# One-hot construction for the kept table: the broadcast lookup indices and where VectorE reads them

A Trainium2 kernel in raw Bass, reviewed for correctness before it was run.

## The reference

~~~python
import numpy as np
import jax
import jax.numpy as jnp
def _softmax(x, axis=-1):
    return jax.nn.softmax(x, axis=axis)
def _gelu(x):
    return jax.nn.gelu(x, approximate=True)
def _silu(x):
    return jax.nn.silu(x)
def _sigmoid(x):
    return jax.nn.sigmoid(x)
def _layernorm(x, axis=-1, eps=1e-05):
    m = jnp.mean(x, axis=axis, keepdims=True)
    v = jnp.var(x, axis=axis, keepdims=True)
    return (x - m) / jnp.sqrt(v + eps)
def _scatter_add(tgt, idx, src, axis=0):
    return tgt.at[idx].add(src)
def _segment_sum(src, seg, n):
    return jax.ops.segment_sum(src, seg, n)
kernel_name = 'mk_rec_standalone_d1_rec_r8_07e430'
def setup_inputs(seed: int=0):
    np.random.seed(seed)
    _w = jnp.asarray
    def _rec_inputs():
        import jax
        import jax.numpy as jnp
        _rk = jax.random.key(seed)
        r_dense_x = -0.00142785 + 1.00275 * jax.random.normal(jax.random.fold_in(_rk, 1), (2048, 13), jnp.float32)
        r_sparse_idx = jax.random.randint(jax.random.fold_in(_rk, 2), (2048, 26, 4), 0, 12500, jnp.int32)
        return (r_dense_x, r_sparse_idx)
    r_dense_x, r_sparse_idx = _rec_inputs()
    def _L0_rec_setup():
        import jax, jax.numpy as jnp
        import numpy as np
        B, T, L = (512, 26, 4)
        N_ROWS, M = (12500, 64)
        LN_BOT = [13, 512, 256, 64]
        LN_TOP = [415, 512, 256, 1]
        def _mlp_params(key, ln):
            Ws, bs = ([], [])
            for i in range(len(ln) - 1):
                n, m = (ln[i], ln[i + 1])
                key, k1, k2 = jax.random.split(key, 3)
                Ws.append(jax.random.normal(k1, (m, n), jnp.float32) * np.sqrt(2.0 / (m + n)))
                bs.append(jax.random.normal(k2, (m,), jnp.float32) * np.sqrt(1.0 / m))
            return (Ws, bs)
        def _dlrm_forward(dense_x, sparse_idx, emb_tables, bot, top):
            x = dense_x
            for W, b in bot:
                x = jax.nn.relu(x @ W.T + b)
            E = jax.vmap(lambda tab, ix: tab[ix].sum(axis=1), in_axes=(0, 1), out_axes=1)(emb_tables, sparse_idx)
            Tcat = jnp.concatenate([x[:, None, :], E], axis=1)
            Z = jnp.einsum('bim,bjm->bij', Tcat, Tcat)
            li, lj = np.tril_indices(T + 1, k=-1)
            Zflat = Z[:, li, lj]
            R = jnp.concatenate([x, Zflat], axis=1)
            h = R
            for i, (W, b) in enumerate(top):
                h = h @ W.T + b
                h = jax.nn.sigmoid(h) if i == len(top) - 1 else jax.nn.relu(h)
            return h
        key = jax.random.key(seed)
        k_dense, k_idx, k_emb, k_bot, k_top = jax.random.split(key, 5)
        dense_x = jax.random.normal(k_dense, (B, LN_BOT[0]), jnp.float32)
        sparse_idx = jax.random.randint(k_idx, (B, T, L), 0, N_ROWS, jnp.int64 if jax.config.jax_enable_x64 else jnp.int32)
        bound = np.sqrt(1.0 / N_ROWS)
        emb_tables = jax.random.uniform(k_emb, (T, N_ROWS, M), jnp.float32, -bound, bound)
        bw, bb = _mlp_params(k_bot, LN_BOT)
        tw, tb = _mlp_params(k_top, LN_TOP)
        return {'dense_x': dense_x, 'sparse_idx': sparse_idx, 'emb_tables': emb_tables, 'bot_W0': bw[0], 'bot_b0': bb[0], 'bot_W1': bw[1], 'bot_b1': bb[1], 'bot_W2': bw[2], 'bot_b2': bb[2], 'top_W0': tw[0], 'top_b0': tb[0], 'top_W1': tw[1], 'top_b1': tb[1], 'top_W2': tw[2], 'top_b2': tb[2]}
    _L0_rec_all = _L0_rec_setup()
    _L0_rec_in = {k: v for k, v in _L0_rec_all.items() if k in ('emb_tables', 'bot_W0', 'bot_b0', 'bot_W1', 'bot_b1', 'bot_W2', 'bot_b2', 'top_W0', 'top_b0', 'top_W1', 'top_b1', 'top_W2', 'top_b2')}
    del _L0_rec_all
    return {'r_dense_x': r_dense_x, 'r_sparse_idx': r_sparse_idx, 'L0_rec_emb_tables': _L0_rec_in['emb_tables'], 'L0_rec_bot_W0': _L0_rec_in['bot_W0'], 'L0_rec_bot_b0': _L0_rec_in['bot_b0'], 'L0_rec_bot_W1': _L0_rec_in['bot_W1'], 'L0_rec_bot_b1': _L0_rec_in['bot_b1'], 'L0_rec_bot_W2': _L0_rec_in['bot_W2'], 'L0_rec_bot_b2': _L0_rec_in['bot_b2'], 'L0_rec_top_W0': _L0_rec_in['top_W0'], 'L0_rec_top_b0': _L0_rec_in['top_b0'], 'L0_rec_top_W1': _L0_rec_in['top_W1'], 'L0_rec_top_b1': _L0_rec_in['top_b1'], 'L0_rec_top_W2': _L0_rec_in['top_W2'], 'L0_rec_top_b2': _L0_rec_in['top_b2']}
def reference(r_dense_x, r_sparse_idx, L0_rec_emb_tables, L0_rec_bot_W0, L0_rec_bot_b0, L0_rec_bot_W1, L0_rec_bot_b1, L0_rec_bot_W2, L0_rec_bot_b2, L0_rec_top_W0, L0_rec_top_b0, L0_rec_top_W1, L0_rec_top_b1, L0_rec_top_W2, L0_rec_top_b2):
    import jax
    import jax.numpy as jnp
    def _L0_rec_ref(dense_x, sparse_idx, emb_tables, bot_W0, bot_b0, bot_W1, bot_b1, bot_W2, bot_b2, top_W0, top_b0, top_W1, top_b1, top_W2, top_b2):
        import jax, jax.numpy as jnp
        import numpy as np
        B, T, L = (512, 26, 4)
        N_ROWS, M = (12500, 64)
        LN_BOT = [13, 512, 256, 64]
        LN_TOP = [415, 512, 256, 1]
        def _mlp_params(key, ln):
            Ws, bs = ([], [])
            for i in range(len(ln) - 1):
                n, m = (ln[i], ln[i + 1])
                key, k1, k2 = jax.random.split(key, 3)
                Ws.append(jax.random.normal(k1, (m, n), jnp.float32) * np.sqrt(2.0 / (m + n)))
                bs.append(jax.random.normal(k2, (m,), jnp.float32) * np.sqrt(1.0 / m))
            return (Ws, bs)
        def _dlrm_forward(dense_x, sparse_idx, emb_tables, bot, top):
            x = dense_x
            for W, b in bot:
                x = jax.nn.relu(x @ W.T + b)
            E = jax.vmap(lambda tab, ix: tab[ix].sum(axis=1), in_axes=(0, 1), out_axes=1)(emb_tables, sparse_idx)
            Tcat = jnp.concatenate([x[:, None, :], E], axis=1)
            Z = jnp.einsum('bim,bjm->bij', Tcat, Tcat)
            li, lj = np.tril_indices(T + 1, k=-1)
            Zflat = Z[:, li, lj]
            R = jnp.concatenate([x, Zflat], axis=1)
            h = R
            for i, (W, b) in enumerate(top):
                h = h @ W.T + b
                h = jax.nn.sigmoid(h) if i == len(top) - 1 else jax.nn.relu(h)
            return h
        bot = [(bot_W0, bot_b0), (bot_W1, bot_b1), (bot_W2, bot_b2)]
        top = [(top_W0, top_b0), (top_W1, top_b1), (top_W2, top_b2)]
        return _dlrm_forward(dense_x, sparse_idx, emb_tables, bot, top)
    y = _L0_rec_ref(r_dense_x, r_sparse_idx, L0_rec_emb_tables, L0_rec_bot_W0, L0_rec_bot_b0, L0_rec_bot_W1, L0_rec_bot_b1, L0_rec_bot_W2, L0_rec_bot_b2, L0_rec_top_W0, L0_rec_top_b0, L0_rec_top_W1, L0_rec_top_b1, L0_rec_top_W2, L0_rec_top_b2)
    return y
_drawn_inputs = setup_inputs
def setup_inputs(seed=0):
    import zlib
    import numpy as np
    out = dict(_drawn_inputs(seed))
    spreads = {}
    factors = {'r_dense_x': 8.0,
     'L0_rec_emb_tables': 8.0,
     'L0_rec_bot_W0': 8.0,
     'L0_rec_bot_b0': 8.0,
     'L0_rec_bot_W1': 6.254,
     'L0_rec_bot_b1': 8.0,
     'L0_rec_bot_W2': 8.0,
     'L0_rec_bot_b2': 28.516,
     'L0_rec_top_W0': 7.646,
     'L0_rec_top_b0': 200.0,
     'L0_rec_top_W1': 4.886,
     'L0_rec_top_b1': 200.0,
     'L0_rec_top_W2': 5.464}
    for name, (base, spread) in spreads.items():
        noise = np.random.default_rng([zlib.crc32(name.encode()), seed]).standard_normal(out[name].shape)
        drawn = base * np.exp(spread * noise) if base else spread * noise
        out[name] = jnp.asarray(drawn.astype(out[name].dtype))
    for name, factor in factors.items():
        out[name] = (out[name] * factor).astype(out[name].dtype)
    return out
~~~

## The kernel before

This version passed the check below.

~~~python
from contextlib import ExitStack
import concourse.bass as bass
from concourse import mybir
F32 = mybir.dt.float32
BF16 = mybir.dt.bfloat16
I32 = mybir.dt.int32
ALU = mybir.AluOpType
ACT = mybir.ActivationFunctionType
AX = mybir.AxisListType
P = 128
Q = 32
ACT_SAMPLES, DVE_SAMPLES = (0, 1), (2, 3)
def dlrm_kernel(nc, dense, sparse_idx, emb, bw0, bb0, bw1, bb1, bw2, bb2, tw0x, tw0z, tb0, tw1, tb1, tw2, tb2, out):
    dense_in, groups, lanes = dense.shape
    samples, tables, lookups = sparse_idx.shape
    rows_per_table = emb.shape[1]
    dim = emb.shape[2]
    assert lanes == P and groups * lanes == samples
    vectors = tables + 1
    assert 2 * dim == P and vectors <= Q
    h1, h2 = bw0.shape[1], bw1.shape[2]
    t1, t2 = tw0x.shape[1], tw1.shape[2]
    kb1, kb2, kt1, kt2 = h1 // P, h2 // P, t1 // P, t2 // P
    assert kb1 == kt1 == 4 and kb2 == kt2 == 2
    column_sets = -(-vectors // 4)
    all_sets = range(column_sets)
    first_sets, last_sets = range(0, 4), range(4, column_sets)
    fetched_tables = tables - 1
    kept = tables - 1
    pairs = -(-fetched_tables // 2)
    assert fetched_tables == 2 * pairs - 1 and pairs == 13
    quads = [range(0, 4), range(4, 8), range(8, 12), range(12, 13)]
    ids_a, ids_b = 7, pairs - 7
    turns = 8
    fours = lanes // turns // 4
    chunk_rows = 125
    chunks = rows_per_table // chunk_rows
    assert chunk_rows * chunks == rows_per_table
    batch = 5
    batches = chunks // batch
    ring = 5
    early = ring
    assert batches == 4 * ring
    pieces = 4
    piece = chunks // pieces
    emb_rows = emb.rearrange("t r d -> (t r) d")
    kept_rows = emb[kept].rearrange("(p c) d -> p c d", c=chunks)
    idx_by_lane = sparse_idx.rearrange("(p g) t l -> p (g t l)", g=groups)
    per_group = tables * lookups
    with ExitStack() as ctx:
        def sb(name, shape, dt=F32):
            return ctx.enter_context(nc.sbuf_tensor(name, shape, dt))
        def ps(name, shape):
            return ctx.enter_context(nc.psum_tensor(name, shape, F32))
        def sem(name):
            return ctx.enter_context(nc.semaphore(name))
        raw_idx = sb("raw_idx", [P, groups * per_group], I32)
        row_ids = sb("row_ids", [P, tables, lookups], I32)
        base_int = sb("base_int", [P, tables, lookups], I32)
        table_base = sb("table_base", [P, tables, lookups])
        fetched = sb("fetched", [P, pairs, 2, lookups, dim])
        sums = sb("sums", [P, pairs, 2, dim])
        identity = sb("identity", [P, P])
        ones = sb("ones", [P, P])
        zeros = sb("zeros", [P, P], BF16)
        vec = sb("vec", [dim + 1, lanes, Q])
        z = sb("z", [P, column_sets, lanes])
        raw_piece = sb("raw_piece", [chunk_rows, 2, piece, dim])
        high_mid = sb("high_mid", [chunk_rows, chunks, 2 * dim], BF16)
        low = sb("low", [chunk_rows, chunks, dim], BF16)
        row_int = sb("row_int", [chunk_rows, chunks], I32)
        row_of = sb("row_of", [chunk_rows, chunks])
        onehot = sb("onehot", [chunk_rows, ring * batch, lookups * lanes], BF16)
        spread = sb("spread", [P, lookups, lanes])
        mid_sums = sb("mid_sums", [dim, lookups, lanes])
        part_sums = sb("part_sums", [dim, 3, lanes])
        high_mid_sum = sb("high_mid_sum", [dim, lanes])
        dense_sb = sb("dense_sb", [dense_in + 1, groups * lanes])
        bw0_sb = sb("bw0_sb", [dense_in + 1, h1])
        bw1_sb = sb("bw1_sb", [P, kb1, h2])
        bb1_sb = sb("bb1_sb", [P, kb2])
        bw2_sb = sb("bw2_sb", [P, kb2, dim])
        bb2_sb = sb("bb2_sb", [dim, 1])
        bh1 = sb("bh1", [P, kb1, lanes])
        bh2 = sb("bh2", [P, kb2, lanes])
        tw0x_sb = sb("tw0x_sb", [dim + 1, t1])
        tw0z_sb = sb("tw0z_sb", [P, column_sets, t1])
        tw1_sb = sb("tw1_sb", [P, kt1, t2])
        tb1_sb = sb("tb1_sb", [P, kt2])
        tw2_sb = sb("tw2_sb", [P, kt2, 1])
        tb2_sb = sb("tb2_sb", [1, 1])
        th1 = sb("th1", [P, kt1, lanes])
        th2 = sb("th2", [P, kt2, lanes])
        y = sb("y", [1, lanes, groups])
        pair_ps = ps("pair_ps", [P, 4, lanes])
        z_ps = [ps(f"z_ps{i}", [P, fours, P]) for i in range(2)]
        index_ps = ps("index_ps", [P, lookups, lanes])
        high_mid_ps = ps("high_mid_ps", [P, lookups, lanes])
        low_ps = ps("low_ps", [P, lookups, lanes])
        first_ps = ps("first_ps", [P, kt1, lanes])
        rest_ps = ps("rest_ps", [P, 4, lanes])
        idx_first = sem("idx_first")
        idx_rest = sem("idx_rest")
        bot_loaded = sem("bot_loaded")
        top_loaded = sem("top_loaded")
        base_made = sem("base_made")
        rows_made = sem("rows_made")
        identity_made = sem("identity_made")
        consts_set = sem("consts_set")
        ids_ready = sem("ids_ready")
        gathered = [sem(f"gathered{k}") for k in range(pairs)]
        reduced = sem("reduced")
        quad_done = sem("quad_done")
        quad_copied = sem("quad_copied")
        bot1_done = sem("bot1_done")
        bot1_relu = sem("bot1_relu")
        bot2_done = sem("bot2_done")
        bot2_relu = sem("bot2_relu")
        bot3_done = sem("bot3_done")
        x_ready = sem("x_ready")
        z_done = sem("z_done")
        z_copied_act = sem("z_copied_act")
        z_copied_dve = sem("z_copied_dve")
        top1_done = sem("top1_done")
        top1_relu = sem("top1_relu")
        top2_done = sem("top2_done")
        top2_relu = sem("top2_relu")
        top3_done = sem("top3_done")
        y_ready = sem("y_ready")
        piece_in = [sem(f"piece_in{i}") for i in range(2)]
        high_made = sem("high_made")
        rest_made = sem("rest_made")
        mid_made = sem("mid_made")
        low_made = sem("low_made")
        spread_made = sem("spread_made")
        index_done = sem("index_done")
        onehot_made = sem("onehot_made")
        onehot_used = sem("onehot_used")
        mid_copied = sem("mid_copied")
        parts_summed = sem("parts_summed")
        high_mid_added = sem("high_mid_added")
        kept_ready = sem("kept_ready")
        stored = sem("stored")
        block = ctx.enter_context(nc.Block())
        def z_from(turn, r, q, sets):
            columns = slice(r * Q + 4 * sets[0] + q, r * Q + 4 * sets[-1] + 4, 4)
            return z_ps[turn % 2][r * Q:(r + 1) * Q, :, columns].rearrange("p n j -> p j n")
        def z_to(turn, r, q, sets):
            return z[q * Q:(q + 1) * Q, sets[0]:sets[-1] + 1, turn * 4 * fours + r:(turn + 1) * 4 * fours:4]
        @block.sync
        def _(sp):
            sp.dma_start(raw_idx[:, 0:per_group], idx_by_lane[:, 0:per_group]).then_inc(idx_first, 16)
            sp.dma_start(raw_idx[:, per_group:], idx_by_lane[:, per_group:]).then_inc(idx_rest, 16)
            for n in range(pieces):
                if n == 2:
                    sp.dma_start(tw0x_sb[0:dim, :], tw0x).then_inc(top_loaded, 16)
                    sp.dma_start(tw0x_sb[dim:dim + 1, :], tb0.rearrange("(a n) -> a n", a=1)).then_inc(top_loaded, 16)
                    sp.dma_start(tw0z_sb[:, :, :], tw0z).then_inc(top_loaded, 16)
                    sp.dma_start(tw1_sb[:, :, :], tw1).then_inc(top_loaded, 16)
                    sp.dma_start(tb1_sb[:, :], tb1).then_inc(top_loaded, 16)
                    sp.dma_start(tw2_sb[:, :, :], tw2).then_inc(top_loaded, 16)
                    sp.dma_start(tb2_sb[:, :], tb2.rearrange("(a n) -> a n", a=1)).then_inc(top_loaded, 16)
                if n >= 2:
                    sp.wait_ge(low_made, n - 1)
                sp.dma_start(raw_piece[:, n % 2, :, :], kept_rows[:, n * piece:(n + 1) * piece, :]).then_inc(piece_in[n % 2], 16)
            sp.wait_ge(y_ready, groups)
            sp.dma_start(out.rearrange("(a n) c -> a (n c)", a=1), y.rearrange("a p g -> a (p g)")).then_inc(stored, 16)
            sp.wait_ge(stored, 16)
        @block.gpsimd
        def _(pool):
            pool.iota(base_int[:, :, :], pattern=[[rows_per_table, tables], [0, lookups]], base=0,
                      channel_multiplier=0).then_inc(base_made, 1)
            pool.wait_ge(base_made, 1)
            pool.tensor_copy(table_base[:, :, :], base_int[:, :, :]).then_inc(base_made, 1)
            pool.iota(row_int[:, :], pattern=[[1, chunks]], base=0, channel_multiplier=chunks).then_inc(rows_made, 1)
            pool.wait_ge(rows_made, 1)
            pool.tensor_copy(row_of[:, :], row_int[:, :]).then_inc(rows_made, 1)
            pool.memset(identity[:, :], 0.0).then_inc(identity_made, 1)
            pool.wait_ge(identity_made, 1)
            pool.affine_select(out=identity[:, :], in_=identity[:, :], compare_op=ALU.not_equal, fill=1.0, base=0,
                               pattern=[[-1, P]], channel_multiplier=1).then_inc(identity_made, 1)
            pool.wait_ge(rows_made, 2)
            pool.wait_ge(identity_made, 2)
            def gather(pair_range, end=fetched_tables):
                for k in pair_range:
                    for t in range(2 * k, min(2 * k + 2, end)):
                        for l in range(lookups):
                            pool.indirect_dma_start(
                                out=fetched[:, k, t % 2, l, :], out_offset=None, in_=emb_rows,
                                in_offset=bass.IndirectOffsetOnAxis(ap=row_ids[:, t, l:l + 1], axis=0),
                            ).then_inc(gathered[k], 16)
            pool.wait_ge(ids_ready, 1)
            gather(range(0, ids_a))
            pool.wait_ge(ids_ready, 2)
            gather(range(ids_a, pairs), tables)
            due_a = pool.alloc_register("due_a")
            due_b = pool.alloc_register("due_b")
            pool.reg_mov(due_a, 3)
            with pool.Fori(1, groups):
                pool.wait_ge(ids_ready, due_a)
                pool.reg_add(due_b, due_a, 1)
                gather(range(0, ids_a))
                pool.wait_ge(ids_ready, due_b)
                pool.reg_add(due_a, due_b, 1)
                gather(range(ids_a, pairs))
        @block.scalar
        def _(act):
            act.dma_start(bw0_sb[1:dense_in + 1, :], bw0).then_inc(bot_loaded, 16)
            act.dma_start(bw0_sb[0:1, :], bb0.rearrange("(a n) -> a n", a=1)).then_inc(bot_loaded, 16)
            act.dma_start(dense_sb[1:dense_in + 1, :], dense.rearrange("k g p -> k (g p)")).then_inc(bot_loaded, 16)
            act.dma_start(bw1_sb[:, :, :], bw1).then_inc(bot_loaded, 16)
            act.dma_start(bb1_sb[:, :], bb1).then_inc(bot_loaded, 16)
            act.dma_start(bw2_sb[:, :, :], bw2).then_inc(bot_loaded, 16)
            act.dma_start(bb2_sb[:, :], bb2).then_inc(bot_loaded, 16)
            for n in range(pieces):
                part = slice(n * piece, (n + 1) * piece)
                act.wait_ge(piece_in[n % 2], 16 * (n // 2 + 1))
                act.activation(high_mid[:, part, 0:dim], raw_piece[:, n % 2, :, :], ACT.Copy).then_inc(high_made, 1)
                act.wait_ge(rest_made, n + 1)
                act.activation(high_mid[:, part, dim:2 * dim], raw_piece[:, n % 2, :, :], ACT.Copy).then_inc(mid_made, 1)
            def copy_mid(g):
                act.wait_ge(onehot_used, batches * g)
                act.activation(mid_sums[:, :, :], high_mid_ps[dim:P, :, :], ACT.Copy).then_inc(mid_copied, 1)
            def copy_quads(g, gathers, first_quad, end_quad):
                for n in range(first_quad, end_quad):
                    quad = quads[n]
                    first, count = 2 * quad[0] + 1, len(quad)
                    act.wait_ge(quad_done, len(quads) * g + (n + 1))
                    last = act.activation(vec[0:dim, :, first:first + 2 * count:2].rearrange("p b k -> p k b"),
                                          pair_ps[0:dim, 0:count, :], ACT.Copy)
                    if 2 * quad[-1] + 1 < gathers:
                        last = act.activation(vec[0:dim, :, first + 1:first + 2 * count:2].rearrange("p b k -> p k b"),
                                              pair_ps[dim:P, 0:count, :], ACT.Copy)
                    last.then_inc(quad_copied, 1)
            def copy_z(begun, sets):
                for turn in range(turns):
                    act.wait_ge(z_done, begun + (turn + 1))
                    for r in ACT_SAMPLES:
                        for q in range(4):
                            last = act.activation(z_to(turn, r, q, sets), z_from(turn, r, q, sets), ACT.Copy)
                    last.then_inc(z_copied_act, 1)
            def finish(g):
                act.wait_ge(top3_done, g + 1)
                act.activation(y[0:1, :, bass.ds(g, 1)].rearrange("a b g -> a (b g)"), rest_ps[0:1, 3, :],
                               ACT.Sigmoid, bias=tb2_sb[0:1, 0:1]).then_inc(y_ready, 1)
            def group(g, gathers):
                copy_quads(g, gathers, 0, len(quads))
                copy_mid(g + 1)
                copy_z(turns * g, all_sets)
                finish(g)
            def last_group(g):
                copy_quads(g, fetched_tables, 0, 2)
                copy_z(turns * g, first_sets)
                copy_quads(g, fetched_tables, 2, len(quads))
                copy_z(turns * (g + 1), last_sets)
                finish(g)
            act.wait_ge(top_loaded, 16 * 7)
            group(0, tables)
            with act.Fori(1, groups - 1) as g:
                group(g, fetched_tables)
            last_group(groups - 1)
        @block.vector
        def _(dve):
            def make_ids(column, half, end=fetched_tables):
                at = slice(0, 2 * ids_a) if half == 0 else slice(2 * ids_a, end)
                index = raw_idx[:, bass.ds(column, per_group)].rearrange("p (t l) -> p t l", l=lookups)
                dve.tensor_tensor(row_ids[:, at, :], index[:, at, :], table_base[:, at, :], ALU.add).then_inc(ids_ready, 1)
            def spread_indices(column):
                index = raw_idx[:, bass.ds(column, per_group)].rearrange("p (t l) -> p l t", l=lookups)[:, :, kept:kept + 1]
                dve.tensor_tensor(spread[:, :, :], index.to_broadcast([P, lookups, lanes]),
                                  identity[:, :].unsqueeze(1).to_broadcast([P, lookups, lanes]),
                                  ALU.mult).then_inc(spread_made, 1)
            def make_onehot(n):
                for k in range(batch):
                    c = n * batch + k
                    last = dve.tensor_scalar(onehot[:, n % ring * batch + k, :],
                                             index_ps[0:chunk_rows, :, :].rearrange("p l b -> p (l b)"),
                                             row_of[:, c:c + 1], None, ALU.is_equal)
                last.then_inc(onehot_made, 1)
            def reduce(g, k, gathers, next_column):
                tables_here = min(2, gathers - 2 * k)
                if k < pairs - 1:
                    dve.wait_ge(gathered[k], 16 * lookups * 2 * (g + 1))
                else:
                    dve.wait_ge(gathered[k], 16 * lookups * (g + 2))
                dve.tensor_reduce(sums[:, k, 0:tables_here, :],
                                  fetched[:, k, 0:tables_here, :, :].rearrange("p t l d -> p t d l"),
                                  AX.X, ALU.add).then_inc(reduced, 1)
                if next_column is not None and k == ids_a - 1:
                    make_ids(next_column, 0)
                if next_column is not None and k == pairs - 1:
                    make_ids(next_column, 1)
            def add_parts(g):
                dve.wait_ge(mid_copied, g)
                for n, rows in enumerate((high_mid_ps[0:dim, :, :], mid_sums[:, :, :], low_ps[0:dim, :, :])):
                    last = dve.tensor_reduce(part_sums[:, n, :], rows.rearrange("p l b -> p b l"), AX.X, ALU.add)
                last.then_inc(parts_summed, 1)
                dve.wait_ge(parts_summed, g)
                dve.tensor_tensor(high_mid_sum[:, :], part_sums[:, 0, :], part_sums[:, 1, :], ALU.add).then_inc(high_mid_added, 1)
                dve.wait_ge(high_mid_added, g)
                dve.tensor_tensor(vec[0:dim, :, 1 + kept], high_mid_sum[:, :], part_sums[:, 2, :], ALU.add).then_inc(kept_ready, 1)
            def relu(g, n):
                if n == "top1":
                    dve.wait_ge(top1_done, g + 1)
                    dve.tensor_scalar(th1[:, :, :], first_ps[:, :, :], 0.0, None, ALU.max).then_inc(top1_relu, 1)
                if n == "top2":
                    dve.wait_ge(top2_done, g + 1)
                    for m in range(kt2):
                        last = dve.tensor_scalar(th2[:, m, :], rest_ps[:, m, :], tb1_sb[:, m:m + 1], 0.0, ALU.add, ALU.max)
                    last.then_inc(top2_relu, 1)
                if n == "bot1":
                    dve.wait_ge(bot1_done, g + 1)
                    dve.tensor_scalar(bh1[:, :, :], first_ps[:, :, :], 0.0, None, ALU.max).then_inc(bot1_relu, 1)
                if n == "bot2":
                    dve.wait_ge(bot2_done, g + 1)
                    for m in range(kb2):
                        last = dve.tensor_scalar(bh2[:, m, :], rest_ps[:, m, :], bb1_sb[:, m:m + 1], 0.0, ALU.add, ALU.max)
                    last.then_inc(bot2_relu, 1)
                if n == "x":
                    dve.wait_ge(bot3_done, g + 1)
                    dve.tensor_scalar(vec[0:dim, :, 0], rest_ps[0:dim, 2, :], bb2_sb[:, 0:1], 0.0, ALU.add,
                                      ALU.max).then_inc(x_ready, 1)
            def copy_z(begun, sets):
                for turn in range(turns):
                    dve.wait_ge(z_done, begun + (turn + 1))
                    for r in DVE_SAMPLES:
                        for q in range(4):
                            last = dve.tensor_copy(z_to(turn, r, q, sets), z_from(turn, r, q, sets))
                    last.then_inc(z_copied_dve, 1)
            def group(g, gathers, prepare):
                next_column = (g + 1) * per_group
                def ahead(first, end):
                    for n in range(first, end) if prepare else ():
                        dve.wait_ge(onehot_used, batches * g + (batches + n - ring + 1))
                        make_onehot(n)
                for k in range(4):
                    reduce(g, k, gathers, next_column)
                for k in range(4, 12):
                    for n in range(early + 2 * (k - 4), min(early + 2 * (k - 4) + 2, batches)):
                        dve.wait_ge(onehot_used, batches * g + (n - ring + 1))
                        make_onehot(n)
                    reduce(g, k, gathers, next_column)
                if prepare:
                    spread_indices((g + 2) * per_group)
                reduce(g, pairs - 1, gathers, next_column)
                copy_z(turns * g, all_sets)
                add_parts(g + 1)
                if prepare:
                    dve.wait_ge(index_done, g + 2)
                ahead(0, 2)
                relu(g, "top1")
                ahead(2, 3)
                relu(g, "top2")
                relu(g + 1, "bot1")
                ahead(3, 4)
                relu(g + 1, "bot2")
                ahead(4, early)
                relu(g + 1, "x")
            def last_group(g):
                for k in range(0, 8):
                    reduce(g, k, fetched_tables, None)
                copy_z(turns * g, first_sets)
                for k in range(8, pairs):
                    reduce(g, k, fetched_tables, None)
                copy_z(turns * (g + 1), last_sets)
                relu(g, "top1")
                relu(g, "top2")
            dve.wait_ge(base_made, 2)
            dve.wait_ge(idx_first, 16)
            make_ids(0, 0)
            make_ids(0, 1, tables)
            dve.memset(ones[:, :], 1.0)
            dve.memset(zeros[:, :], 0.0)
            dve.memset(dense_sb[0:1, :], 1.0)
            dve.memset(vec[0:dim, :, vectors:Q], 0.0)
            dve.memset(vec[dim:dim + 1, :, 0], 1.0).then_inc(consts_set, 1)
            dve.wait_ge(identity_made, 2)
            dve.wait_ge(idx_rest, 16)
            spread_indices(per_group)
            dve.wait_ge(bot_loaded, 16 * 7)
            relu(0, "bot1")
            relu(0, "bot2")
            relu(0, "x")
            for n in range(pieces):
                part = slice(n * piece, (n + 1) * piece)
                raw = raw_piece[:, n % 2, :, :]
                dve.wait_ge(high_made, n + 1)
                dve.tensor_tensor(raw, raw, high_mid[:, part, 0:dim], ALU.subtract).then_inc(rest_made, 1)
                dve.wait_ge(mid_made, n + 1)
                dve.tensor_tensor(low[:, part, :], raw, high_mid[:, part, dim:2 * dim], ALU.subtract).then_inc(low_made, 1)
            dve.wait_ge(rows_made, 2)
            dve.wait_ge(index_done, 1)
            for n in range(early):
                make_onehot(n)
            dve.wait_ge(top_loaded, 16 * 7)
            group(0, tables, True)
            with dve.Fori(1, groups - 2) as g:
                group(g, fetched_tables, True)
            group(groups - 2, fetched_tables, False)
            last_group(groups - 1)
        @block.tensor
        def _(pe):
            def bottom(g, follows):
                for m in range(kb1):
                    last = pe.matmul(first_ps[:, m, :], bw0_sb[:, m * P:(m + 1) * P], dense_sb[:, bass.ds(g * lanes, lanes)],
                                     start=True, stop=True)
                last.then_inc(bot1_done, 1)
                pe.wait_ge(bot1_relu, g + 1)
                if follows:
                    pe.wait_ge(y_ready, g)
                for m in range(kb2):
                    for k in range(kb1):
                        last = pe.matmul(rest_ps[:, m, :], bw1_sb[:, k, m * P:(m + 1) * P], bh1[:, k, :],
                                         start=(k == 0), stop=(k == kb1 - 1))
                last.then_inc(bot2_done, 1)
                pe.wait_ge(bot2_relu, g + 1)
                for k in range(kb2):
                    last = pe.matmul(rest_ps[0:dim, 2, :], bw2_sb[:, k, :], bh2[:, k, :],
                                     start=(k == 0), stop=(k == kb2 - 1))
                last.then_inc(bot3_done, 1)
            def broadcast_indices(g):
                pe.wait_ge(spread_made, g)
                pe.matmul(index_ps[:, :, :].rearrange("p l b -> p (l b)"), ones[:, :],
                          spread[:, :, :].rearrange("p l b -> p (l b)"), start=True, stop=True).then_inc(index_done, 1)
            high_mid_out = high_mid_ps[:, :, :].rearrange("p l b -> p (l b)")
            low_out = low_ps[0:dim, :, :].rearrange("p l b -> p (l b)")
            both = ((high_mid, high_mid_out), (low, low_out))
            def add_batch(first_chunk, slot, opens, closes):
                for k in range(batch):
                    for weights, rows in both:
                        w = weights[:, bass.ds(first_chunk + k, 1), :].rearrange("p c d -> p (c d)")
                        last = pe.matmul(rows, w, onehot[:, slot * batch + k, :],
                                         start=(opens and k == 0), stop=(closes and k == batch - 1))
                last.then_inc(onehot_used, 1)
            def add_round(n, made, opens=False, closes=False):
                for slot in range(ring):
                    pe.wait_ge(onehot_made, made + (slot + 1))
                    add_batch((n * ring + slot) * batch, slot, opens and slot == 0, closes and slot == ring - 1)
            def transposes(g, n, gathers):
                if n > 0:
                    pe.wait_ge(quad_copied, len(quads) * g + n)
                for k in quads[n]:
                    pe.wait_ge(reduced, pairs * g + (k + 1))
                    width = P if 2 * k + 1 < gathers else dim
                    last = pe.matmul(pair_ps[0:width, k - quads[n][0], :],
                                     sums[:, k, 0:width // dim, :].rearrange("p t d -> p (t d)"),
                                     identity[:, :], start=True, stop=True)
                last.then_inc(quad_done, 1)
            def gram(begun, sets):
                for turn in range(turns):
                    if turn >= 2:
                        pe.wait_ge(z_copied_act, begun + (turn - 1))
                        pe.wait_ge(z_copied_dve, begun + (turn - 1))
                    columns = slice(4 * sets[0], 4 * sets[-1] + 4)
                    for n in range(fours):
                        b = 4 * (turn * fours + n)
                        four = vec[0:dim, b:b + 4, :]
                        last = pe.matmul(z_ps[turn % 2][:, n, :].rearrange("p (b j) -> p b j", b=4)[:, :, columns],
                                         four.rearrange("p b i -> p (b i)"), four[:, :, columns],
                                         start=True, stop=True)
                    last.then_inc(z_done, 1)
            def top_first(begun, sets):
                pe.wait_ge(z_copied_act, begun + turns)
                pe.wait_ge(z_copied_dve, begun + turns)
                for m in range(kt1):
                    if sets[0] == 0:
                        pe.matmul(first_ps[:, m, :], tw0x_sb[:, m * P:(m + 1) * P], vec[:, :, 0],
                                  start=(m == 0), stop=False, skip_group_check=True)
                    for c in sets:
                        last = pe.matmul(first_ps[:, m, :], tw0z_sb[:, c, m * P:(m + 1) * P], z[:, c, :],
                                         start=False, stop=(c == column_sets - 1), skip_group_check=True)
                return last
            def top_rest(g):
                pe.wait_ge(top1_relu, g + 1)
                for m in range(kt2):
                    for k in range(kt1):
                        last = pe.matmul(rest_ps[:, m, :], tw1_sb[:, k, m * P:(m + 1) * P], th1[:, k, :],
                                         start=(k == 0), stop=(k == kt1 - 1))
                last.then_inc(top2_done, 1)
                pe.wait_ge(top2_relu, g + 1)
                for k in range(kt2):
                    last = pe.matmul(rest_ps[0:1, 3, :], tw2_sb[:, k, :], th2[:, k, :],
                                     start=(k == 0), stop=(k == kt2 - 1))
                last.then_inc(top3_done, 1)
            def group(g, gathers, prepare):
                transposes(g, 0, gathers)
                if gathers < tables:
                    pe.wait_ge(kept_ready, g)
                add_round(0, batches * g, opens=True)
                add_round(1, batches * g + ring)
                transposes(g, 1, gathers)
                add_round(2, batches * g + 2 * ring)
                add_round(3, batches * g + 3 * ring, closes=True)
                transposes(g, 2, gathers)
                transposes(g, 3, gathers)
                if prepare:
                    broadcast_indices(g + 2)
                pe.wait_ge(x_ready, g + 1)
                pe.wait_ge(quad_copied, len(quads) * g + len(quads))
                gram(turns * g, all_sets)
                top_first(turns * g, all_sets).then_inc(top1_done, 1)
                top_rest(g)
                bottom(g + 1, True)
            def last_group(g):
                transposes(g, 0, fetched_tables)
                transposes(g, 1, fetched_tables)
                pe.wait_ge(x_ready, g + 1)
                pe.wait_ge(kept_ready, g)
                pe.wait_ge(quad_copied, len(quads) * g + 2)
                gram(turns * g, first_sets)
                top_first(turns * g, first_sets)
                transposes(g, 2, fetched_tables)
                transposes(g, 3, fetched_tables)
                pe.wait_ge(quad_copied, len(quads) * (g + 1))
                gram(turns * (g + 1), last_sets)
                top_first(turns * (g + 1), last_sets).then_inc(top1_done, 1)
                top_rest(g)
            pe.wait_ge(bot_loaded, 16 * 7)
            pe.wait_ge(consts_set, 1)
            bottom(0, False)
            broadcast_indices(1)
            pe.wait_ge(low_made, pieces)
            pe.wait_ge(mid_made, pieces)
            pe.wait_ge(identity_made, 2)
            pe.wait_ge(top_loaded, 16 * 7)
            group(0, tables, True)
            with pe.Fori(1, groups - 2) as g:
                group(g, fetched_tables, True)
            group(groups - 2, fetched_tables, False)
            last_group(groups - 1)
def kernel(r_dense_x, r_sparse_idx, L0_rec_emb_tables, L0_rec_bot_W0, L0_rec_bot_b0, L0_rec_bot_W1, L0_rec_bot_b1,
           L0_rec_bot_W2, L0_rec_bot_b2, L0_rec_top_W0, L0_rec_top_b0, L0_rec_top_W1, L0_rec_top_b1, L0_rec_top_W2,
           L0_rec_top_b2):
    import numpy as np
    import concourse.bacc as bacc
    from concourse.bass_utils import run_bass_kernel_spmd
    samples, tables, _ = r_sparse_idx.shape
    dim = L0_rec_emb_tables.shape[2]
    groups = samples // P
    vectors = tables + 1
    def transposed(w):
        w = np.asarray(w)
        return w.T.reshape(w.shape[1] // P, P, w.shape[0]).transpose(1, 0, 2)
    def by_partition(b):
        return np.asarray(b).reshape(-1, P).T
    top_w0 = np.asarray(L0_rec_top_W0)
    top_w0z = np.zeros((P, -(-vectors // 4), top_w0.shape[0]), top_w0.dtype)
    j, i = np.tril_indices(vectors, k=-1)
    top_w0z[Q * (j % 4) + i, j // 4, :] = top_w0[:, dim:].T
    arrays = {
        "dense": np.asarray(r_dense_x).reshape(P, groups, -1).transpose(2, 1, 0),
        "sparse_idx": np.asarray(r_sparse_idx),
        "emb": np.asarray(L0_rec_emb_tables),
        "bw0": np.asarray(L0_rec_bot_W0).T,
        "bb0": np.asarray(L0_rec_bot_b0),
        "bw1": transposed(L0_rec_bot_W1),
        "bb1": by_partition(L0_rec_bot_b1),
        "bw2": transposed(L0_rec_bot_W2),
        "bb2": np.asarray(L0_rec_bot_b2).reshape(-1, 1),
        "tw0x": top_w0[:, :dim].T,
        "tw0z": top_w0z,
        "tb0": np.asarray(L0_rec_top_b0),
        "tw1": transposed(L0_rec_top_W1),
        "tb1": by_partition(L0_rec_top_b1),
        "tw2": transposed(L0_rec_top_W2),
        "tb2": np.asarray(L0_rec_top_b2),
    }
    arrays = {f"in_{name}": np.ascontiguousarray(a) for name, a in arrays.items()}
    nc = bacc.Bacc("TRN2", target_bir_lowering=False, num_devices=1)
    args = [nc.dram_tensor(name, a.shape, mybir.dt.from_np(a.dtype), kind="ExternalInput").ap() for name, a in arrays.items()]
    out = nc.dram_tensor("out_y", (samples, 1), F32, kind="ExternalOutput").ap()
    dlrm_kernel(nc, *args, out)
    return run_bass_kernel_spmd(nc, [arrays], core_ids=[0]).results[0]["out_y"]
~~~

## The change

VectorE builds 100 one-hot chunks per group by comparing the broadcast lookup indices with a per-partition row number. The change copies those indices once per group from the PSUM bank `index_ps` into an int16 SBUF tile, `index16`, and every `make_onehot` compare then reads that tile. Every index is below 12500, so int16 holds it exactly. With 16-bit SBUF input and 16-bit SBUF output the compares become eligible for VectorE's fast two-port modes, which a PSUM fp32 source rules out.

~~~diff
--- before.py
+++ after.py
@@ -71,8 +71,10 @@
         row_int = sb("row_int", [chunk_rows, chunks], I32)
         row_of = sb("row_of", [chunk_rows, chunks])
         onehot = sb("onehot", [chunk_rows, ring * batch, lookups * lanes], BF16)
         spread = sb("spread", [P, lookups, lanes])
+        index16 = sb("index16", [P, lookups, lanes], mybir.dt.int16)
+        i16 = sem("i16")
         mid_sums = sb("mid_sums", [dim, lookups, lanes])
         part_sums = sb("part_sums", [dim, 3, lanes])
         high_mid_sum = sb("high_mid_sum", [dim, lanes])
         dense_sb = sb("dense_sb", [dense_in + 1, groups * lanes])
@@ -273,9 +275,9 @@
             def make_onehot(n):
                 for k in range(batch):
                     c = n * batch + k
                     last = dve.tensor_scalar(onehot[:, n % ring * batch + k, :],
-                                             index_ps[0:chunk_rows, :, :].rearrange("p l b -> p (l b)"),
+                                             index16[0:chunk_rows, :, :].rearrange("p l b -> p (l b)"),
                                              row_of[:, c:c + 1], None, ALU.is_equal)
                 last.then_inc(onehot_made, 1)
             def reduce(g, k, gathers, next_column):
                 tables_here = min(2, gathers - 2 * k)
@@ -346,8 +348,10 @@
                 copy_z(turns * g, all_sets)
                 add_parts(g + 1)
                 if prepare:
                     dve.wait_ge(index_done, g + 2)
+                    dve.tensor_copy(index16[:, :, :], index_ps[:, :, :]).then_inc(i16,1)
+                    dve.wait_ge(i16, g+2)
                 ahead(0, 2)
                 relu(g, "top1")
                 ahead(2, 3)
                 relu(g, "top2")
@@ -389,8 +393,10 @@
                 dve.wait_ge(mid_made, n + 1)
                 dve.tensor_tensor(low[:, part, :], raw, high_mid[:, part, dim:2 * dim], ALU.subtract).then_inc(low_made, 1)
             dve.wait_ge(rows_made, 2)
             dve.wait_ge(index_done, 1)
+            dve.tensor_copy(index16[:, :, :], index_ps[:, :, :]).then_inc(i16,1)
+            dve.wait_ge(i16, 1)
             for n in range(early):
                 make_onehot(n)
             dve.wait_ge(top_loaded, 16 * 7)
             group(0, tables, True)
~~~

## The check

The check is the build for the chip, then a run in the instruction-level simulator with its race detector on. The run must end, and the outputs must be finite and agree with the reference within bounds. The ways it can end:

A. it passes
B. a data race: two accesses to the same memory (SBUF, PSUM or DRAM) that nothing orders, a PSUM bank conflict among them
C. a semaphore race: a wait that different increments can meet, or an increment or clear that is not ordered with a wait and can change what the wait sees
D. deadlock or hang: instructions wait on each other for ever, whether the build finds the cycle, the simulator stops, or the run times out
E. NaN or inf turns up in an output or on the way
F. wrong values: finite, but they differ from the reference by more than the check allows
G. a read of memory that was never written or still holds another tile's data, or an access out of bounds
H. the build refuses the kernel: no space, an operand or instruction that the hardware rules do not allow, or a check of the builder such as low-precision accumulation
I. the chip stops the program with an error

## The review, before the run

**Write then read of `index16`, both on VectorE.** The Trainium skill's VectorE page warns that program order alone does not make a same-engine read-after-write safe. Both copies carry `.then_inc(i16,1)` and a wait follows before the first compare. The prologue raises `i16` to 1 and waits for 1. Group 0 raises it to 2 and waits for `g+2` = 2. The loop `dve.Fori(1, groups - 2)` covers g = 1..13, ending at 15 and waiting for 15. Group 14 has `prepare` False and `last_group` builds no one-hots, so neither copies nor waits. Only VectorE increments or waits on this semaphore, one increment per wait.

**Rewriting `index16` after earlier compares.** In group g the copy follows `add_parts(g + 1)`, which waits for `mid_copied` g+1. ScalarE gives that after `onehot_used` reaches 20(g+1). TensorE reaches that count only after waiting for `onehot_made` up to 20(g+1). Those 20 batches are exactly the readers of the old indices: five built ahead, fifteen inside the group. The five compares in a batch share one increment on the last, as the passing version did for `onehot` itself. This hazard is closed.

**`index_ps`, written by TensorE and now read once.** The copy follows `dve.wait_ge(index_done, g + 2)`, or `index_done` 1 in the prologue. The next write is `broadcast_indices(g + 3)`, which waits for `spread_made` g+3. VectorE issues that `spread_indices` in the next group, after it has waited for `i16`, so the copy has finished. The eight PSUM tensors take 2 KiB per partition each, one bank apiece, so no other tensor shares this bank.

**Which group's indices are held.** The prologue holds group 1. Group 0 finishes batches 5..19 from it, then loads group 2 before `ahead(0, 2)`. Each later trip does the same. Group 14 finishes batches 5..19 from the group 15 indices loaded at g = 13. No compare crosses a change of contents.

**Numerics.** Each broadcast sum has one nonzero term, and the earlier version already needed it exact for `is_equal`. Indices run 0..12499, inside int16's 32767, and convert back to fp32 exactly. `row_of` stays fp32, matching the VectorE page's fp32 arithmetic with converted integer operands. Mixed integer and fp32 operands already occur in `make_ids` and `spread_indices`.

**Shapes and initialisation.** The matmul fills 128 × 512 of `index_ps`; the copy fills all of `index16`; compares read rows 0..124. Input and output are separate tensors, so a two-port mode cannot read its own output. All two-input VectorE instructions start at partition 0, so the mixed-quadrant hang does not arise.

**Space.** Summing the SBUF tensors gives about 195,900 bytes per partition before and 196,900 after, since `index16` adds 1,024. The skill's SBUF page puts usable space near 208 KiB, or 212,992 bytes. This fits, though it would exceed a 192 KiB cap. One more semaphore is added to about 65.

**Ports.** Two-port compares can block GpSimd's descriptor writing while they run. That costs time only, because every gather is waited for through `gathered[k]`.

**Least trusted place.** The builder's acceptance of `is_equal` with int16 data, an fp32 pointer scalar and bf16 output comes first, with the SBUF total next. Neither shows a broken rule.

Chances: A 90%, B 3%, C 1%, D 1%, E 0.5%, F 1.5%, G 0.5%, H 2%, I 0.5%.

Forecast: A.

## The result

The version passed the check.

## An earlier try

An earlier version of this change failed with a data race:

~~~text
RaceCondition: Single-core race (core 0)
READ(index16) without proper synchronization with prior op WRITE(index16) which is DVE instruction #21, but this READ is only synchronized with DVE instructions through #19.
Prior Instruction I-1150 : DVE TensorCopy wait:S[index_done]>=1 out=[dt.int16@index16_set:[[512, 128], [1, 512]]] in=[dt.float32@index_ps_set:[[512, 128], [1, 512]]] 
Current Instruction I-1151 : DVE TensorScalarPtr out=[dt.bfloat16@onehot_set:[[12800, 125], [1, 512]]] in=[dt.int16@index16_set:[[512, 125], [1, 512]], dt.float32@row_of_set:[[100, 125], [1, 1]]] op0=AluOpType.is_equal reverse0=False op1=AluOpType.bypass reverse1=False apply_transpose=False is_tensor_scalar_addr=False is_scalar_tensor_tensor=False is_tensor_tensor_scan=False negate_second_output=False 
~~~

From that version to this one:

~~~diff
--- before.py
+++ after.py
@@ -73,6 +73,7 @@
         onehot = sb("onehot", [chunk_rows, ring * batch, lookups * lanes], BF16)
         spread = sb("spread", [P, lookups, lanes])
         index16 = sb("index16", [P, lookups, lanes], mybir.dt.int16)
+        i16 = sem("i16")
         mid_sums = sb("mid_sums", [dim, lookups, lanes])
         part_sums = sb("part_sums", [dim, 3, lanes])
         high_mid_sum = sb("high_mid_sum", [dim, lanes])
@@ -348,7 +349,8 @@
                 add_parts(g + 1)
                 if prepare:
                     dve.wait_ge(index_done, g + 2)
-                    dve.tensor_copy(index16[:, :, :], index_ps[:, :, :])
+                    dve.tensor_copy(index16[:, :, :], index_ps[:, :, :]).then_inc(i16,1)
+                    dve.wait_ge(i16, g+2)
                 ahead(0, 2)
                 relu(g, "top1")
                 ahead(2, 3)
@@ -392,7 +394,8 @@
                 dve.tensor_tensor(low[:, part, :], raw, high_mid[:, part, dim:2 * dim], ALU.subtract).then_inc(low_made, 1)
             dve.wait_ge(rows_made, 2)
             dve.wait_ge(index_done, 1)
-            dve.tensor_copy(index16[:, :, :], index_ps[:, :, :])
+            dve.tensor_copy(index16[:, :, :], index_ps[:, :, :]).then_inc(i16,1)
+            dve.wait_ge(i16, 1)
             for n in range(early):
                 make_onehot(n)
             dve.wait_ge(top_loaded, 16 * 7)
~~~

## Which parts matter

Each of these was run through the same check:

- the change without its part at lines 350 to 350 (from `ahead(0, 2)`) of the kernel before: gave wrong values ("output 0 (2048, 1): relative error 1.318e-01 (under 2e-2 is asked for); farthest at (68, 0): 1.0 for 0.0")
- the change without its part at lines 393 to 393 (from `for n in range(early):`) of the kernel before: read memory that it had not written, or went out of bounds ("RuntimeError: Attempt to read data for sbuf tensor index16 (id: 24) accessed memory that's uninitialized")

## Why

**The compare after the copy.** This place decides the change. `index16` is written by a VectorE `tensor_copy` and read at once by VectorE compares. The earlier try had the same copy with no increment and no wait. It was refused at the first copy, the one with `wait:S[index_done]>=1`: the compare was "only synchronized with DVE instructions through #19", while the copy was #21.

The wait on `index_done` orders the copy behind TensorE's matmul and says nothing of the copy's own writes. In this version `.then_inc(i16,1)` sits on the copy and `dve.wait_ge(i16, 1)`, or `dve.wait_ge(i16, g+2)`, stands before the first reader.

The counts match. The prologue raises `i16` to 1, group 0 to 2, and the loop over g = 1 to 13 to 15, each trip waiting for exactly the value it makes. A constant 2 in place of `g+2` would have been met early on later trips (not run).

**The copy over old readers.** `index16` has one buffer, so the next copy must follow all twenty batches that used the old indices. It comes after `add_parts(g + 1)`, whose wait for `mid_copied` depends on ScalarE's `act.wait_ge(onehot_used, batches * g)`, called with g+1. TensorE raises `onehot_used` only after `pe.wait_ge(onehot_made, made + (slot + 1))`. So 20(g+1) used batches imply 20(g+1) made ones, and the compares behind them are finished. The wait for `index_done` g+2 gives the same order, since `broadcast_indices(g + 2)` stands after all four `add_round` calls in TensorE's program. A copy moved ahead of `add_parts` together with that wait would lose the first chain but keep the second (not run).

**Both copies are needed.** The prologue copy serves the first five batches and group 0's remaining fifteen. Without it the run stopped on a read of uninitialised `index16`. Without the copy in `group`, the tile keeps the first set of indices, and the output was wrong by a relative error of 1.318e-01. So the tile must be refreshed each time the indices change, after the old readers and before `ahead(0, 2)`.

**`index_ps` reused.** TensorE overwrites it in the next group's `broadcast_indices`, behind `spread_made`. VectorE issues that `spread_indices` only after passing the wait on `i16`, so the sole reader of the bank is finished by then.

**Values.** Indices are below 12500 and fit int16, whose largest value is 32767. The VectorE page of the Trainium skill says that integer operands are converted to fp32 and stay exact below 2^24, so comparing with the fp32 `row_of` is exact. No assert names int16, but `chunk_rows * chunks == rows_per_table` and `batches == 4 * ring` together admit only 12500 to 13000 rows, which fit. A table of more than 32768 rows would not fit, and the kernel would need another dtype (not run).

**Space.** The tile adds 1,024 bytes per partition to about 195,900, and the build accepted it.

**Not settled.** The two waits were added together, so no run shows the one in `group` to be needed by itself. It guards the same pattern as the reported one. No run shows whether the compares became faster.

## On a chip

The VectorE page of the Trainium skill reports stale reads on trn2 when one VectorE instruction reads what the previous one wrote with no semaphore, so the waits on `i16` matter on a chip as well as in the race detector. Whether an int16 `is_equal` against an fp32 per-partition scalar enters a faster perf mode on the chip, and how long the compares then hold up GpSimd's descriptor writing, is not settled by the simulator pass or by anything shown.

## The review in hindsight

The forecast of A was right. The deciding step was the first one: "program order alone does not make a same-engine read-after-write safe", followed by a count of `i16` over the prologue, group 0 and the loop. That is the very hazard on which the earlier try was refused, and the review closed it with the lines that were added to cure it.

The second step, the chain from `mid_copied` through `onehot_used` to `onehot_made`, closed the reuse of the single buffer. The walk through which group's indices are held agrees with both runs with a copy left out: stale indices in one, uninitialised memory in the other.

The place it trusted least, the builder's acceptance of int16 with an fp32 pointer scalar, turned out sound. One count was off: the version before has 55 semaphores, not about 65. No other flaw shows in the argument.

## What to carry to other kernels

When a value read from PSUM is staged through a new SBUF tile, the copy becomes a producer of its own: a wait on the matmul's semaphore does not cover it. Even on one engine, put an increment on the copy and a wait before the first reader, and make the wait value rise with the trip. Then check that the copy is repeated wherever the source changes, the prologue included, and that every reader of the old contents is finished before the tile is overwritten.
